# Spike one-hot handling through the odd rate columns, mask check by quarters, and the output-row projection split over four column slabs

A Trainium2 kernel in raw Bass, reviewed for correctness before it was run.

## The reference

~~~python
import numpy as np
import jax
import jax.numpy as jnp
def _softmax(x, axis=-1):
    return jax.nn.softmax(x, axis=axis)
def _gelu(x):
    return jax.nn.gelu(x, approximate=True)
def _silu(x):
    return jax.nn.silu(x)
def _sigmoid(x):
    return jax.nn.sigmoid(x)
def _layernorm(x, axis=-1, eps=1e-05):
    m = jnp.mean(x, axis=axis, keepdims=True)
    v = jnp.var(x, axis=axis, keepdims=True)
    return (x - m) / jnp.sqrt(v + eps)
def _scatter_add(tgt, idx, src, axis=0):
    return tgt.at[idx].add(src)
def _segment_sum(src, seg, n):
    return jax.ops.segment_sum(src, seg, n)
kernel_name = 'mk_cond_resid_d2_seqx_r2_a6ed5a'
def setup_inputs(seed: int=0):
    np.random.seed(seed)
    _w = jnp.asarray
    def _rec_inputs():
        import jax
        import jax.numpy as jnp
        _rk = jax.random.key(seed)
        x = -0.0003929 + 0.9999 * jax.random.normal(jax.random.fold_in(_rk, 1), (2, 2048, 512), jnp.float32)
        _lenS = 2048 - jax.random.randint(jax.random.fold_in(_rk, 7), (2,), 0, max(1, 2048 // 4) + 1, jnp.int32)
        _lenS2 = 2048 - jax.random.randint(jax.random.fold_in(_rk, 8), (2,), 0, max(1, 2048 // 4) + 1, jnp.int32)
        cond_1024 = jax.random.uniform(jax.random.fold_in(_rk, 11), (2, 512), jnp.float32, 0.0, 0.999994)
        _validS = jnp.arange(2048)[None, :] < _lenS[:, None]
        _validS2 = jnp.arange(2048)[None, :] < _lenS2[:, None]
        _causal = jnp.tril(jnp.ones((2048, 2048), dtype=bool))
        mask_SxS_bk0 = jnp.logical_not(jnp.broadcast_to(_validS[0:1, :], (2048, 2048)))
        return (x, cond_1024, mask_SxS_bk0)
    x, cond_1024, mask_SxS_bk0 = _rec_inputs()
    def _L0_cond_setup():
        import jax, jax.numpy as jnp
        import numpy as np
        DT = 0.001
        T_SUBSTEPS = 4
        key = jax.random.key(seed)
        k1, k2 = jax.random.split(key)
        inputs = jax.random.normal(k1, (32, 256, 512), dtype=jnp.float32)
        initial_state = jax.random.uniform(k2, (32, 512), dtype=jnp.float32)
        return {'inputs': inputs, 'initial_state': initial_state}
    _L0_cond_all = _L0_cond_setup()
    _L0_cond_in = {k: v for k, v in _L0_cond_all.items() if k in ()}
    del _L0_cond_all
    def _L1_cond_setup():
        import jax, jax.numpy as jnp
        import numpy as np
        B, T, D, H = (2, 1024, 512, 16)
        E = D // H
        key = jax.random.key(seed)
        ks = jax.random.split(key, 7)
        s = 1.0 / np.sqrt(D)
        return {'x': jax.random.normal(ks[0], (B, T, D), dtype=jnp.float32), 't': jax.random.normal(ks[1], (B, D), dtype=jnp.float32), 'mask': jnp.tril(jnp.ones((T, T), dtype=bool)), 'Wq': jax.random.normal(ks[2], (D, D), dtype=jnp.float32) * s, 'Wk': jax.random.normal(ks[3], (D, D), dtype=jnp.float32) * s, 'Wv': jax.random.normal(ks[4], (D, D), dtype=jnp.float32) * s, 'Wt': jax.random.normal(ks[5], (D, D), dtype=jnp.float32) * s, 'Wo': jax.random.normal(ks[6], (D, D), dtype=jnp.float32) * s}
    _L1_cond_all = _L1_cond_setup()
    _L1_cond_in = {k: v for k, v in _L1_cond_all.items() if k in ('Wq', 'Wk', 'Wv', 'Wt', 'Wo')}
    del _L1_cond_all
    return {'x': x, 'cond_1024': cond_1024, 'mask_SxS_bk0': mask_SxS_bk0, 'L1_cond_Wq': _L1_cond_in['Wq'], 'L1_cond_Wk': _L1_cond_in['Wk'], 'L1_cond_Wv': _L1_cond_in['Wv'], 'L1_cond_Wt': _L1_cond_in['Wt'], 'L1_cond_Wo': _L1_cond_in['Wo']}
def reference(x, cond_1024, mask_SxS_bk0, L1_cond_Wq, L1_cond_Wk, L1_cond_Wv, L1_cond_Wt, L1_cond_Wo):
    import jax
    import jax.numpy as jnp
    def _L0_cond_ref(inputs, initial_state):
        import jax, jax.numpy as jnp
        import numpy as np
        DT = 0.001
        T_SUBSTEPS = 4
        rates = jax.nn.relu(inputs) * DT
        def step(voltage, rate_t):
            spikes = voltage
            for _ in range(T_SUBSTEPS):
                voltage = voltage + rate_t
                spikes = jnp.floor(voltage)
                voltage = voltage - spikes
            return (voltage, spikes)
        _, all_spikes = jax.lax.scan(step, initial_state, jnp.swapaxes(rates, 0, 1))
        return jnp.swapaxes(all_spikes, 0, 1) / DT
    def _L1_cond_ref(x, t, mask, Wq, Wk, Wv, Wt, Wo):
        import jax, jax.numpy as jnp
        import numpy as np
        B, T, D, H = (2, 1024, 512, 16)
        E = D // H
        b, seq, d = x.shape
        h, e = (H, d // H)
        q = (x @ Wq.T).reshape(b, seq, h, e).transpose(0, 2, 1, 3)
        k = (x @ Wk.T).reshape(b, seq, h, e).transpose(0, 2, 1, 3)
        v = (x @ Wv.T).reshape(b, seq, h, e).transpose(0, 2, 1, 3)
        tp = (t @ Wt.T).reshape(b, h, e)
        a = jnp.einsum('bhe,bhse->bhs', tp, q)
        qmod = jnp.einsum('bhs,bhse->bhe', a, q)
        qmod = jnp.broadcast_to(qmod[:, :, None, :], (b, h, seq, e))
        scores = jnp.einsum('bhte,bhse->bhts', qmod, k) / jnp.sqrt(jnp.asarray(e, x.dtype))
        neg = jnp.asarray(jnp.finfo(scores.dtype).min, scores.dtype)
        scores = jnp.where(mask, scores, neg)
        attn = jax.nn.softmax(scores, axis=-1)
        o = jnp.einsum('bhts,bhse->bhte', attn, v)
        o = o.transpose(0, 2, 1, 3).reshape(b, seq, d)
        return o @ Wo.T
    x = x + _L0_cond_ref(x, cond_1024)
    x = x + _L1_cond_ref(x, cond_1024, mask_SxS_bk0, L1_cond_Wq, L1_cond_Wk, L1_cond_Wv, L1_cond_Wt, L1_cond_Wo)
    return x
_drawn_inputs = setup_inputs
def setup_inputs(seed=0):
    import zlib
    import numpy as np
    out = dict(_drawn_inputs(seed))
    spreads = {}
    factors = {}
    for name, (base, spread) in spreads.items():
        noise = np.random.default_rng([zlib.crc32(name.encode()), seed]).standard_normal(out[name].shape)
        drawn = base * np.exp(spread * noise) if base else spread * noise
        out[name] = jnp.asarray(drawn.astype(out[name].dtype))
    for name, factor in factors.items():
        out[name] = (out[name] * factor).astype(out[name].dtype)
    return out
~~~

## The kernel before

This version passed the check below.

Parts that the change does not touch are left out, as marked.

~~~python
import concourse.bass as bass
from concourse import mybir
from contextlib import ExitStack
def spiking_residual_attention(nc, x, cond, mask, wq, wk, wv, wt, wo, out, FORCE=None):
    fp32 = mybir.dt.float32
    i32 = mybir.dt.int32
    u8 = mybir.dt.uint8
    ALU = mybir.AluOpType
    ACT = mybir.ActivationFunctionType
    AX = mybir.AxisListType.X
    B, SEQ, D = x.shape
    H = 16
    E = D // H
    P = 128
    G = D // P
    SUB = 4
    CHUNK = 512
    NC = SEQ // CHUNK
    TPC = CHUNK // P
    NT = SEQ // P
    HG = P // E
    SLAB = 32
    SLOTS = NC + 2
    DT = 0.001
    PER_SPIKE = 999.99993896484375
    SCALE = float(E) ** -0.5
    NEG = -3.4028234663852886e38
    ARENA = 12970
# ... lines 29 to 37 left out
    with ctx:
        def sb(name, shape, dt=fp32):
            return ctx.enter_context(nc.sbuf_tensor(name, shape, dt))
        def pb(name):
            return ctx.enter_context(nc.psum_tensor(name, [P, 512], fp32))
        def sem(name):
            return ctx.enter_context(nc.semaphore(name))
# ... lines 45 to 55 left out
        U = sb("U", [P, G, B, SLAB])
# ... lines 57 to 75 left out
        osel = sb("osel", [P, G, SLAB])
        ocol = sb("ocol", [P, G])
        vinit = sb("vinit", [P, B, G])
        rstar = sb("rstar", [P, B * NC, G])
        vend = sb("vend", [P, B * NC, G])
        cnt = sb("cnt", [P, 2, G])
        vprev = sb("vprev", [P, G])
        vpre = sb("vpre", [P, G])
        nvlt = sb("nvlt", [P, G])
        vstar = sb("vstar", [P, G])
        spk = sb("spk", [P, G])
        below1 = sb("below1", [P, 1])
        good = sb("good", [P, 3])
        goodall = sb("goodall", [P, 1])
        xorsum = sb("xorsum", [P, 1])
        verdict = sb("verdict", [P, 1], i32)
        arena = sb("arena", [P, ARENA])
        at = [0]
        def cut(n, fresh=False):
            if fresh:
                at[0] = 0
            at[0] += n
            assert at[0] <= ARENA
            return arena[:, at[0] - n:at[0]]
        rate2 = cut(G * 2 * CHUNK, True).rearrange("p (g n) -> p g n", g=G)
        PATH = 2 * CHUNK + 2
        path = cut(G * PATH).rearrange("p (g n) -> p g n", g=G)
# ... lines 103 to 137 left out
        USE_WT, USE_WQ, USE_WV, USE_WO = 0, G, 2 * G, 3 * G + TPC
# ... lines 139 to 144 left out
        def pe_transpose_tile(dst, src):
            for i, s in enumerate(src):
                last = nc.tensor.transpose(dst[:, i * P:(i + 1) * P], s, ident[:, :])
            return last
        def slab(i):
            return slice(i * SLAB, (i + 1) * SLAB)
        def pe_A(b, slot):
# ... lines 152 to 251 left out
        s_o = sem("s_o")
        s_same = sem("s_same")
        s_path = sem("s_path")
        s_abv = sem("s_abv")
        s_cnt = sem("s_cnt")
        s_hot = sem("s_hot")
        s_rs = sem("s_rs")
        s_rst = sem("s_rst")
        s_late = sem("s_late")
        s_spk = sem("s_spk")
        s_sc1 = sem("s_sc1")
        s_x1L = sem("s_x1L")
        s_yp = sem("s_yp")
        s_orow = sem("s_orow")
        s_add = sem("s_add")
        s_add2 = sem("s_add2")
        s_xor = sem("s_xor")
        s_xs = sem("s_xs")
        s_gd = sem("s_gd")
        s_vd = sem("s_vd")
        s_dve = sem("s_dve")
        s_badp = sem("s_badp")
        UNITS = B * NC * G
        with nc.Block() as block:
            @block.sync
            def _(sp):
# ... lines 278 to 281 left out
                load_x(0, 0)
                sp.dma_start(row0, row0_words.to_broadcast([P, SEQ // 4])).then_inc(s_row0, 16)
                def load_mask(q):
                    n = NT * (SEQ // 4) // NC
                    sp.dma_start(masks[:, q * n:(q + 1) * n], mask_words[:, q * n:(q + 1) * n]).then_inc(s_mask[q], 16)
                load_mask(0)
                sp.dma_start(wstage, w_rows(wt)).then_inc(s_wt, 16)
# ... lines 289 to 291 left out
                load_mask(2)
                load_x(0, 2)
                load_mask(3)
                load_x(0, 3)
                sp.dma_start(wk_sb[:, :, :], w_rows(wk)).then_inc(s_wk, 16)
                for c in range(NC):
                    sp.dma_start(mask0[slab(c), :], mask[0:1, c * CHUNK:(c + 1) * CHUNK]
                                 .to_broadcast([SLAB, CHUNK])).then_inc(s_mrow, 16)
                sp.wait_ge(s_bk, USE_WT + G)
                sp.dma_start(wstage, w_rows(wv)).then_inc(s_wv, 16)
                sp.wait_ge(s_bk, USE_WV + G)
                sp.dma_start(wstage, w_rows(wo)).then_inc(s_wo, 16)
                sp.wait_ge(s_xs, 1)
                for c in range(NC):
                    load_x(1, c)
                for b in range(B):
                    for q in range(NC):
                        if b == 0:
                            sp.wait_ge(s_add, (q + 1) * TPC)
                        else:
                            sp.wait_ge(s_add, NT + (q + 1) * TPC // 2)
                            sp.wait_ge(s_add2, (q + 1) * TPC // 2)
                        t0 = b * NT + q * TPC
                        sp.dma_start(out_t[b, :, q * TPC:(q + 1) * TPC, :], xn[:, t0:t0 + TPC, :]).then_inc(s_out, 16)
                sp.wait_ge(s_out, 16 * B * NC)
            @block.gpsimd
            def _(pool):
                nc.gpsimd.memset(ident[:, :], 0.0).then_inc(s_const, 1)
                pool.wait_ge(s_const, 1)
                nc.gpsimd.affine_select(out=ident[:, :], in_=ident[:, :], compare_op=ALU.not_equal, fill=1.0,
                                        base=0, pattern=[[-1, P]], channel_multiplier=1).then_inc(s_const, 1)
                nc.gpsimd.memset(ones[:, :], 1.0).then_inc(s_const, 1)
                nc.gpsimd.iota(left_ii, pattern=[[-1, CHUNK + 1]], base=CHUNK, channel_multiplier=0).then_inc(s_iota, 1)
                pool.wait_ge(s_iota, 1)
                nc.gpsimd.tensor_copy(left, left_ii).then_inc(s_steps, 1)
                nc.gpsimd.memset(headmask[:, :], 0.0)
                nc.gpsimd.memset(U[:, :, :, :], 0.0)
                nc.gpsimd.memset(vec[:, :, :, :], 0.0)
                nc.gpsimd.memset(below1[:, :], -BELOW1)
                nc.gpsimd.memset(w_sb[:, :, :], 0.0).then_inc(s_const, 1)
                pool.wait_ge(s_const, 4)
                nc.gpsimd.memset(headmask[:, 0:HG], 1.0).then_inc(s_const, 1)
                pool.wait_ge(s_const, 5)
                nc.gpsimd.affine_select(out=headmask[:, 0:HG], in_=headmask[:, 0:HG], compare_op=ALU.is_ge, fill=0.0,
                                        base=0, pattern=[[-E, HG]], channel_multiplier=1).then_inc(s_const, 1)
                pool.wait_ge(s_const, 6)
                nc.gpsimd.affine_select(out=headmask[:, 0:HG], in_=headmask[:, 0:HG], compare_op=ALU.is_gt, fill=0.0,
                                        base=E, pattern=[[E, HG]], channel_multiplier=-1).then_inc(s_const, 1)
                def fill(b):
                    if b == 0:
                        pool.wait_ge(s_condT, 1)
                    else:
                        pool.wait_ge(s_pp, b)
                    nc.gpsimd.memset(prob, NEG).then_inc(s_neg, 1)
                def add_rows(b):
                    pool.wait_ge(s_orow, b + 1)
                    for t in range(NT):
                        if b == 0 or t % 2 == 0:
                            nc.gpsimd.tensor_tensor(xn[:, b * NT + t, :], xn[:, b * NT + t, :], orow,
                                                    ALU.add).then_inc(s_add, 1)
                def unit_rates(b, c):
                    for g in range(G):
                        u = (b * NC + c) * G + g
                        pool.wait_ge(s_hot, u + 1)
                        nc.gpsimd.tensor_tensor(spikes[:, g, :], spikes[:, g, :], rate2[:, g, 0:2 * CHUNK:2],
                                                ALU.mult).then_inc(s_rs, 1)
                def unit_spikes(b, c, units):
                    k = b * NC + c
                    pool.wait_ge(s_spk, k + 1)
                    for g in range(units):
                        pool.wait_ge(s_rst, k * G + g + 1)
                        nc.gpsimd.tensor_scalar(spikes[:, g, :], spikes[:, g, :], 0.0, spk[:, g:g + 1],
                                                ALU.is_gt, ALU.mult).then_inc(s_sc1, 1)
                    for g in range(units):
                        u = k * G + g
                        pool.wait_ge(s_xT, u + 1)
                        pool.wait_ge(s_sc1, u + 1)
                        xs = xT[:, chunk_slot(b, c), g, :]
                        nc.gpsimd.tensor_tensor(xs, xs, spikes[:, g, :], ALU.add).then_inc(s_x1T, 1)
                fill(0)
                for b in range(B):
                    for c in range(NC):
                        unit_rates(b, c)
                        unit_spikes(b, c, G // 2 if (b, c) == (B - 1, NC - 1) else G)
                        if (b, c) == (1, 2):
# ... lines 377 to 380 left out
            def _(act):
                def bank_evict(use, dst):
                    act.wait_ge(s_bk, use + 1)
                    nc.scalar.copy(dst, pbk[use % 2][:, :]).then_inc(s_bkout, 1)
                def weight_evict(dst, use):
                    for k in range(G):
                        bank_evict(use + k, dst[:, k, :])
                def unit_evict(b, c):
                    for g in range(G):
                        u = (b * NC + c) * G + g
                        act.wait_ge(s_pin, u + 1)
                        if u >= G:
                            act.wait_ge(s_late, u - G + 1)
                            act.wait_ge(s_rs, u - G + 1)
                        nc.scalar.activation(rate2[:, g, :].rearrange("p (n two) -> p n two", two=2),
                                             pin[u % 2][:, :].unsqueeze(2).to_broadcast([P, CHUNK, 2]),
# ... lines 397 to 399 left out
                        if g == 0 and b * NC + c == SLOTS - 3:
                            act.wait_ge(s_tp, 1)
                        nc.scalar.copy(xT[:, chunk_slot(b, c), g, :], pin[u % 2][:, :]).then_inc(s_xT, 1)
                act.wait_ge(s_const, 5)
                def unit_count(b, c):
                    for g in range(G):
                        u = (b * NC + c) * G + g
                        act.wait_ge(s_path, u + 1)
                        if u:
                            act.wait_ge(s_cnt, u)
                        nc.scalar.activation(above, path[:, g, 3:PATH:2], ACT.Relu, bias=below1[:, :]).then_inc(s_abv, 1)
                        act.wait_ge(s_abv, u + 1)
                        nc.scalar.activation(above, above, ACT.Sign,
                                             accum_out=cnt[:, (b * NC + c) % 2, g:g + 1]).then_inc(s_cnt, 1)
                def unit_rstar(b, c):
                    for g in range(G):
                        u = (b * NC + c) * G + g
                        act.wait_ge(s_rs, u + 1)
                        act.wait_ge(s_cnt, u - g + G)
                        if u:
                            act.wait_ge(s_rst, u)
                        nc.scalar.activation(above, spikes[:, g, :], ACT.Copy,
                                             accum_out=rstar[:, b * NC + c, g:g + 1]).then_inc(s_rst, 1)
                def back_evict(b, c):
                    for t in range(TPC):
                        bank_evict(use_back(b * NC + c) + t, xn[:, b * NT + c * TPC + t, :])
                def A_evict(b, c):
                    n = b * NC + c
                    act.wait_ge(s_Ar, n + 1)
                    nc.scalar.copy(A_rows[:, :], pAP[:, 0:P]).then_inc(s_Are, 1)
                    act.wait_ge(s_Ap, n + 1)
                    if n >= 2:
                        act.wait_ge(s_Yc, n - 1)
                    nc.scalar.copy(A_sb[:, n % 2, :, :], pAP[:, P:2 * P].rearrange("p (t h) -> p t h", t=TPC)
# ... lines 434 to 436 left out
                def mid_y(b):
                    act.wait_ge(s_Yc, NC * (b + 1))
                    nc.scalar.copy(rows[:, :], pY[:, :]).then_inc(s_Ye, 1)
                    act.wait_ge(s_yc, b + 1)
                    nc.scalar.copy(vec[:, :, :, 0:HG], by_group(ps_comb[:, :, 0:H])).then_inc(s_y, 1)
                    act.wait_ge(s_qp, b + 1)
                    nc.scalar.copy(he_rows[:, :], ps_rows).then_inc(s_qe, 1)
                def mid_w(b):
                    act.wait_ge(s_wp, b + 1)
                    nc.scalar.mul(rows[:, :], pY[:, :], SCALE).then_inc(s_wr, 1)
                    act.wait_ge(s_wtr, b + 1)
                    nc.scalar.copy(by_group(w_sb[:, :, 0:H]), pS[:, :].rearrange(
                        "p (k j h) -> p k j h", k=G, j=G)[:, :, :, 0:HG]).then_inc(s_w, 1)
                def mid_exp(b):
                    act.wait_ge(s_mx, b + 1)
                    nc.scalar.activation(prob, prob, ACT.Exp, bias=nmx[:, :],
                                         accum_out=psum_rows[:, :]).then_inc(s_ex, 1)
                    act.wait_ge(s_pp, b + 1)
                    nc.scalar.copy(pT[:, :, :], pY[:, :].rearrange("p (t n) -> p t n", t=TPC)).then_inc(s_pT, 1)
                def mid_part(b):
                    act.wait_ge(s_mb, b + 1)
                    nc.scalar.activation(part[:, :], ps_mcol, ACT.Exp, bias=mx[:, :], scale=-1.0).then_inc(s_f, 1)
                def mid_z(b):
                    act.wait_ge(s_zp, b + 1)
                    nc.scalar.copy(rows[:, :], pS[:, :]).then_inc(s_ze, 1)
                    act.wait_ge(s_zc, b + 1)
                    nc.scalar.copy(vec[:, :, :, 0:HG], by_group(ps_comb[:, :, 0:H])).then_inc(s_z, 1)
                    act.wait_ge(s_op, b + 1)
                    nc.scalar.copy(he_rows[:, :], ps_rows).then_inc(s_oe, 1)
                def mid_row(b):
                    act.wait_ge(s_yp, b + 1)
                    if b:
                        act.wait_ge(s_add, NT)
                    nc.scalar.copy(orow, pS[:, :]).then_inc(s_orow, 1)
                act.wait_ge(s_condT, 1)
                cols = pM[:, 0:B * G].rearrange("p (b g) -> p b g", b=B)
                nc.scalar.copy(vinit[:, :, :], cols).then_inc(s_vinit, 1)
                nc.scalar.copy(tcol[:, :, :], cols.rearrange("p b g -> p g b")).then_inc(s_tcol, 1)
                unit_evict(0, 0)
                unit_count(0, 0)
                weight_evict(wtT, USE_WT)
                unit_rstar(0, 0)
                weight_evict(wqT, USE_WQ)
                unit_evict(0, 1)
                unit_count(0, 1)
                unit_rstar(0, 1)
                unit_evict(0, 2)
                weight_evict(wvT, USE_WV)
                A_evict(0, 0)
                back_evict(0, 0)
                act.wait_ge(s_xor, NC)
                nc.scalar.activation(masks_f, masks, ACT.Square, accum_out=xorsum[:, :]).then_inc(s_xs, 1)
                unit_count(0, 2)
                unit_rstar(0, 2)
                unit_evict(0, 3)
                weight_evict(woT, USE_WO)
                A_evict(0, 1)
                back_evict(0, 1)
                unit_count(0, 3)
                unit_rstar(0, 3)
                unit_evict(1, 0)
                A_evict(0, 2)
                back_evict(0, 2)
                unit_count(1, 0)
                unit_rstar(1, 0)
                unit_evict(1, 1)
                A_evict(0, 3)
                back_evict(0, 3)
                mid_y(0)
                unit_count(1, 1)
                unit_rstar(1, 1)
# ... lines 508 to 533 left out
            def _(dve):
                n = [0]
                def link(ins):
                    n[0] += 1
                    ins.then_inc(s_dve, 1)
                    dve.wait_ge(s_dve, n[0])
                def mark(ins):
                    n[0] += 1
                    ins.then_inc(s_dve, 1)
                def catch_up():
                    dve.wait_ge(s_dve, n[0])
                def chunk(b, c, mid):
# ... lines 546 to 552 left out
                    for g in range(G):
                        dve.wait_ge(s_rate, u0 + g + 1)
                        nc.vector.tensor_tensor_scan(path[:, g, 2:PATH], rate2[:, g, :], rate2[:, g, :],
                                                     path[:, g, 1:2], ALU.add, ALU.add).then_inc(s_path, 1)
                    mid(0)
                    def mark_step(g):
# ... lines 559 to 561 left out
                        nc.vector.tensor_scalar(spikes[:, g, :], left[:, 0:CHUNK], cn[:, g:g + 1], None,
                                                ALU.is_equal).then_inc(s_hot, 1)
                    def voltage_before(g):
                        mark(nc.vector.scalar_tensor_tensor(junk, left, cn[:, g:g + 1], path[:, g, 1:PATH:2],
                                                            ALU.is_equal, ALU.mult, accum_out=vprev[:, g:g + 1]))
                    mark_step(0)
                    mark_step(1)
                    dve.wait_ge(s_path, u0 + G)
                    voltage_before(0)
                    mark_step(2)
                    mark_step(3)
                    for g in range(1, G):
                        catch_up()
                        voltage_before(g)
                    catch_up()
                    for g in range(G):
                        nc.vector.scalar_tensor_tensor(
                            late[:, g, :].rearrange("p (n two) -> p n two", two=2),
                            path[:, g, 1:PATH - 2:2].unsqueeze(2).to_broadcast([P, CHUNK, 2]), 1.0,
                            rate2[:, g, :].rearrange("p (n two) -> p n two", two=2), ALU.is_ge,
                            ALU.mult).then_inc(s_late, 1)
                    mid(1)
                    rs = rstar[:, k, :]
                    dve.wait_ge(s_rst, u0 + G)
                    link(nc.vector.tensor_tensor(vpre[:, :], vprev[:, :], rs, ALU.add))
                    for _ in range(SUB - 1):
                        link(nc.vector.scalar_tensor_tensor(nvlt[:, :], vpre[:, :], 1.0, vpre[:, :], ALU.is_ge,
                                                            ALU.subtract))
                        link(nc.vector.tensor_tensor(vpre[:, :], rs, nvlt[:, :], ALU.subtract))
                    mark(nc.vector.scalar_tensor_tensor(nvlt[:, :], vpre[:, :], 1.0, vpre[:, :], ALU.is_ge,
                                                        ALU.subtract))
                    if k:
                        dve.wait_ge(s_sc1, u0)
                    n[0] += 1
                    nc.vector.tensor_scalar(spk[:, :], vpre[:, :], 1.0, PER_SPIKE, ALU.is_ge,
                                            ALU.mult).then_inc(s_dve, 1)
                    catch_up()
                    nc.vector.tensor_scalar(vstar[:, :], nvlt[:, :], -1.0, None, ALU.mult).then_inc(s_spk, 1)
                    dve.wait_ge(s_spk, k + 1)
                    dve.wait_ge(s_late, u0 + G)
                    for g in range(G):
                        mark(nc.vector.tensor_tensor_scan(late[:, g, :], late[:, g, :], late[:, g, :],
                                                          vstar[:, g:g + 1], ALU.add, ALU.add))
                    catch_up()
                    link(nc.vector.tensor_copy(vend[:, k, :], late[:, :, 2 * CHUNK - 1]))
                    mid(2)
                def last_spikes(b, c):
                    for g in range(G // 2, G):
                        u = (b * NC + c) * G + g
                        dve.wait_ge(s_rst, u + 1)
                        mark(nc.vector.tensor_scalar(spikes[:, g, :], spikes[:, g, :], 0.0, spk[:, g:g + 1],
                                                     ALU.is_gt, ALU.mult))
                    for g in range(G // 2, G):
                        u = (b * NC + c) * G + g
                        dve.wait_ge(s_xT, u + 1)
                        catch_up()
                        xs = xT[:, chunk_slot(b, c), g, :]
                        nc.vector.tensor_tensor(xs, xs, spikes[:, g, :], ALU.add).then_inc(s_x1L, 1)
                def time_vector():
                    dve.wait_ge(s_tp, 1)
                    dve.wait_ge(s_const, 7)
                    for b in range(B):
                        nc.vector.tensor_tensor(tpd[:, :, b, :],
                                                ps_tp[:, :, b].unsqueeze(2).to_broadcast([P, G, HG]), hm_b(),
                                                ALU.mult).then_inc(s_tpd, 1)
                def time_products():
                    dve.wait_ge(s_Up, 1)
                    nc.vector.tensor_copy(U[:, :, :, 0:H], ps_U).then_inc(s_U, 1)
                def compare_masks(q):
# ... lines 631 to 634 left out
                    nc.vector.tensor_tensor(words, words, row0.unsqueeze(1).to_broadcast([P, TPC, SEQ // 4]),
                                            ALU.bitwise_xor).then_inc(s_xor, 1)
                def mid_q(b):
                    dve.wait_ge(s_qt, b + 1)
                    nc.vector.tensor_tensor(qsel[:, :, :], ps_cols, hm_slab(), ALU.mult).then_inc(s_q, 1)
                def mid_scores(b):
                    dve.wait_ge(s_neg, b + 1)
                    dve.wait_ge(s_mrow, 16 * NC)
                    dve.wait_ge(s_sp, b + 1)
                    nc.vector.copy_predicated(prob, mask0, pS[:, :]).then_inc(s_sc, 1)
                    dve.wait_ge(s_sc, b + 1)
                    link(nc.vector.reduce_max(mx[:, :], prob, AX))
                    nc.vector.tensor_scalar(nmx[:, :], mx[:, :], -1.0, None, ALU.mult).then_inc(s_mx, 1)
                def mid_max(b):
                    dve.wait_ge(s_mt, b + 1)
# ... lines 650 to 652 left out
                def mid_share(b):
                    dve.wait_ge(s_f, b + 1)
                    nc.vector.tensor_tensor(share[:, :], part[:, :], psum_rows[:, :], ALU.mult).then_inc(s_sh, 1)
                def mid_comb(b):
                    dve.wait_ge(s_tot, b + 1)
                    link(nc.vector.reciprocal(rtot[:, :], ps_tot))
                    nc.vector.tensor_scalar(comb[:, :], same[:, :], part[:, :], rtot[:, :], ALU.mult,
                                            ALU.mult).then_inc(s_cb, 1)
                def mid_o(b):
                    dve.wait_ge(s_ot, b + 1)
                    link(nc.vector.tensor_tensor(osel[:, :, :], ps_cols, hm_slab(), ALU.mult))
                    nc.vector.reduce_sum(ocol[:, :], osel[:, :, :], AX).then_inc(s_o, 1)
                dve.wait_ge(s_const, 3)
                nc.vector.reduce_sum(same[:, :], ident[:, :].rearrange("p (i h) -> p h i", i=G), AX).then_inc(s_same, 1)
                dve.wait_ge(s_same, 1)
                nc.vector.tensor_copy(same_all[:, :, :], same[:, :].unsqueeze(1).to_broadcast([P, G, SLAB])
# ... lines 669 to 681 left out
                        chunk(b, c, mid)
                last_spikes(B - 1, NC - 1)
                mid_o(0)
                link(nc.vector.tensor_scalar(junk[:, 0:B * G], vinit[:, :, :].rearrange("p b g -> p (b g)"), 1.0,
                                             None, ALU.is_lt))
                link(nc.vector.tensor_reduce(good[:, 0:1], junk[:, 0:B * G], AX, ALU.min))
                link(nc.vector.tensor_scalar(junk[:, 0:UNITS], rstar[:, :, :].rearrange("p k g -> p (k g)"), 1.0,
                                             None, ALU.is_lt))
                link(nc.vector.tensor_reduce(good[:, 1:2], junk[:, 0:UNITS], AX, ALU.min))
                link(nc.vector.tensor_scalar(junk[:, 0:UNITS], vend[:, :, :].rearrange("p k g -> p (k g)"), 1.0,
                                             None, ALU.is_lt))
                link(nc.vector.tensor_reduce(good[:, 2:3], junk[:, 0:UNITS], AX, ALU.min))
                link(nc.vector.tensor_reduce(goodall[:, :], good[:, :], AX, ALU.min))
                dve.wait_ge(s_xs, 1)
                nc.vector.scalar_tensor_tensor(goodall[:, :], xorsum[:, :], 0.0, goodall[:, :], ALU.is_equal,
                                               ALU.mult).then_inc(s_gd, 1)
                for mid in (mid_q, mid_scores, mid_max, mid_share, mid_comb, mid_o):
                    mid(1)
                dve.wait_ge(s_badp, 1)
                nc.vector.tensor_scalar(verdict[:, :], ps_bad, FORCE or P - 0.5, None,
                                        ALU.is_lt).then_inc(s_vd, 1)
                dve.wait_ge(s_orow, B)
                for t in range(1, NT, 2):
                    nc.vector.tensor_tensor(xn[:, NT + t, :], xn[:, NT + t, :], orow, ALU.add).then_inc(s_add2, 1)
            @block.tensor
            def _(pe):
                def bank_fill(use, src):
                    if use >= 2:
# ... lines 710 to 722 left out
                def back(b, c):
# ... lines 724 to 737 left out
                    if k > 0:
                        pe.wait_ge(s_A, k)
                    nc.tensor.transpose(pAP[:, P:2 * P], A_rows[:, :], ident[:, :]).then_inc(s_Ap, 1)
                    for t in range(1, TPC):
                        bank_fill(use_back(k) + t, [xT[:, slot, g, t * P:(t + 1) * P] for g in range(G)])
# ... lines 743 to 747 left out
                def mid_y(b):
                    pe.wait_ge(s_Ye, b + 1)
                    pe.wait_ge(s_same, 2)
                    pe_combine(same[:, :]).then_inc(s_yc, 1)
                    pe.wait_ge(s_y, b + 1)
                    pe_heads(wqT).then_inc(s_qp, 1)
                    pe.wait_ge(s_qe, b + 1)
                    nc.tensor.transpose(pM[:, P:2 * P], he_rows[:, :], ident[:, :]).then_inc(s_qt, 1)
                def mid_w(b):
                    pe.wait_ge(s_q, b + 1)
# ... lines 758 to 760 left out
                    if b:
                        pe.wait_ge(s_orow, b)
                    pe_transpose_tile(pS, [rows[:, k * P:(k + 1) * P] for k in range(G)]).then_inc(s_wtr, 1)
                    pe.wait_ge(s_w, b + 1)
                    pe_scores(b).then_inc(s_sp, 1)
                def mid_exp(b):
                    pe.wait_ge(s_mx, b + 1)
                    nc.tensor.transpose(ps_mrow, mx[:, :], ident[:, :]).then_inc(s_mt, 1)
                    pe.wait_ge(s_ex, b + 1)
                    pe_transpose_tile(pY, [prob[:, t * P:(t + 1) * P] for t in range(TPC)]).then_inc(s_pp, 1)
                    pe.wait_ge(s_mr, b + 1)
                    nc.tensor.matmul(ps_mcol, mrow_all.rearrange("o c h -> o (c h)"), ident[0:1, 0:1],
                                     start=True, stop=True).then_inc(s_mb, 1)
                    pe.wait_ge(s_pT, b + 1)
                    pe_z(b).then_inc(s_zp, 1)
                def mid_tot(b):
                    pe.wait_ge(s_sh, b + 1)
                    nc.tensor.matmul(ps_tot, same_all[:, :, :].rearrange("p c h -> p (c h)"), share[:, :],
                                     start=True, stop=True).then_inc(s_tot, 1)
                def mid_z(b):
                    pe.wait_ge(s_cb, b + 1)
                    pe.wait_ge(s_ze, b + 1)
                    pe_combine(comb[:, :]).then_inc(s_zc, 1)
                    pe.wait_ge(s_z, b + 1)
                    pe_heads(wvT).then_inc(s_op, 1)
                    pe.wait_ge(s_oe, b + 1)
                    nc.tensor.transpose(pM[:, P:2 * P], he_rows[:, :], ident[:, :]).then_inc(s_ot, 1)
                def mid_row(b):
                    pe.wait_ge(s_o, b + 1)
                    for j in range(G):
                        last = nc.tensor.matmul(pS[:, :], ocol[:, j:j + 1].to_broadcast([P, P]), woT[:, j, :],
                                                start=(j == 0), stop=(j == G - 1))
                    last.then_inc(s_yp, 1)
                pe.wait_ge(s_const, 7)
                pe.wait_ge(s_cond, 16)
                nc.tensor.transpose(pM[:, 0:B * G], cond_rows, ident[0:B * G, 0:B * G]).then_inc(s_condT, 1)
                unit_in(0, 0)
                pe.wait_ge(s_wt, 16)
                weight(wstage, USE_WT)
                pe.wait_ge(s_wq, 16)
                weight(wq_sb, USE_WQ)
                pe.wait_ge(s_bkout, USE_WT + G)
                pe.wait_ge(s_tcol, 1)
                unit_in(0, 1)
                for j in range(G):
# ... lines 806 to 838 left out
                mid_row(0)
                pe.wait_ge(s_gd, 1)
                nc.tensor.matmul(ps_bad, ones[:, :].to_broadcast([P, P]), goodall[:, :], start=True, stop=True).then_inc(s_badp, 1)
                mid_y(1)
                mid_w(1)
# ... lines 844 to 851 left out
        S = cut(SEQ)
        ST = cut(SEQ)
        O = cut(D)
        OT = cut(D).rearrange("p (j n) -> p j n", j=G)
# ... lines 856 to 916 left out
        with nc.Block() as block:
            @block.sync
            def _(sp):
                bad = sp.value_load(verdict[0:1, 0:1])
                with sp.If(bad > 0):
                    sp.sem_inc(g_out, 16)
                    for b in range(B):
# ... lines 924 to 927 left out
                        with sp.Fori(0, NT) as t:
# ... lines 929 to 931 left out
                            sp.dma_start(out_t[b, :, bass.ds(t, 1), :],
                                         res.unsqueeze(1)).then_inc(g_out, 16)
                    sp.wait_ge(g_out, 16 * (B * NT + 1))
                sp.end_ifs()
            @block.gpsimd
            def _(pool):
                bad = pool.value_load(verdict[0:1, 0:1])
                with pool.If(bad > 0):
                    nc.gpsimd.memset(sel, 1.0).then_inc(g_sel, 1)
                    pool.wait_ge(g_sel, 1)
                    nc.gpsimd.affine_select(out=sel, in_=sel, compare_op=ALU.is_ge, fill=0.0, base=0,
                                            pattern=[[1, H * P]], channel_multiplier=-P).then_inc(g_sel, 1)
                    pool.wait_ge(g_sel, 2)
                    nc.gpsimd.affine_select(out=sel, in_=sel, compare_op=ALU.is_gt, fill=0.0, base=P,
                                            pattern=[[-1, H * P]], channel_multiplier=P).then_inc(g_sel, 1)
                    with pool.Fori(0, B * NT * H) as i:
                        pool.wait_ge(g_st, i + 1)
                        pool.sem_inc(g_go, 1)
                        nc.gpsimd.memset(S, NEG).then_inc(g_neg, 1)
                pool.end_ifs()
            @block.scalar
            def _(act):
                bad = act.value_load(verdict[0:1, 0:1])
                with act.If(bad > 0):
                    act.sem_inc(g_ev, 1)
                    act.sem_inc(g_bev, 1)
                    for b in range(B):
                        with act.Fori(0, NC) as c:
                            with act.Fori(0, TPC) as t:
                                act.wait_ge(g_tp, c * TPC + t + (b * NT + 2))
                                nc.scalar.copy(xT[:, bass.ds(c, 1), :, bass.ds(t * P, P)],
                                               pin[0][:, :].rearrange("p (g n) -> p g n", g=G).unsqueeze(1)).then_inc(g_ev, 1)
                        with act.Fori(0, NT) as t:
                            act.wait_ge(g_btp, t + (b * NT + 2))
                            nc.scalar.copy(xn[:, bass.ds(t + b * NT, 1), :], pin[1][:, :].unsqueeze(1)).then_inc(g_bev, 1)
                        for c in range(NC):
                            k = b * NC + c
                            act.wait_ge(g_A, k + 1)
                            nc.scalar.copy(gA, pAP[:, 0:TPC * H]).then_inc(g_Ae, 1)
                        act.wait_ge(g_Y, NC * (b + 1))
                        nc.scalar.copy(gy, pY[:, 0:G * H].rearrange("p (k h) -> p k h", k=G)).then_inc(g_ye, 1)
# ... lines 973 to 995 left out
            def _(dve):
                bad = dve.value_load(verdict[0:1, 0:1])
                with dve.If(bad > 0):
                    dve.sem_inc(g_res, 1)
                    dve.wait_ge(g_sel, 3)
                    OPS = 1 + SUB * 7 + 2
# ... lines 1002 to 1142 left out
_INS = ['x', 'cond_1024', 'mask_SxS_bk0', 'L1_cond_Wq', 'L1_cond_Wk', 'L1_cond_Wv', 'L1_cond_Wt', 'L1_cond_Wo']
_OUTS = [((2, 2048, 512), 'float32')]
def kernel(**inputs):
# ... lines 1146 to 1151 left out
    for name in _INS:
        a = _np.ascontiguousarray(inputs[name])
        arrays[f"in_{name}_dram"] = a
        args.append(nc.dram_tensor(f"in_{name}_dram", a.shape, _mybir.dt.from_np(a.dtype), kind="ExternalInput").ap())
    for i, (shape, dtype) in enumerate(_OUTS):
        dt = _mybir.dt.from_np(_np.dtype(dtype))
        args.append(nc.dram_tensor(f"out_{i}_dram", shape, dt, kind="ExternalOutput").ap())
# ... lines 1159 to 1163 left out
~~~

## The change

The change shortens the tail of each chunk and of each batch. The rate at the spiking step is now written into the odd columns of `rate2`, so `spikes` stays a pure one-hot and can be scaled by `spk` without a wait of its own on `s_rst`. The squared mask comparison is done per quarter, so it spreads through ScalarE's schedule. The output projection runs as four independent 32-column matmuls into the slabs of `pS`, which are then summed and broadcast by one matmul with `same[:, 0:1]`.

~~~diff
--- before.py
+++ after.py
@@ -84,11 +84,11 @@
         nvlt = sb("nvlt", [P, G])
         vstar = sb("vstar", [P, G])
         spk = sb("spk", [P, G])
         below1 = sb("below1", [P, 1])
-        good = sb("good", [P, 3])
+        good = sb("good", [P, 4])
         goodall = sb("goodall", [P, 1])
-        xorsum = sb("xorsum", [P, 1])
+        xorsum = sb("xorsum", [P, NC])
         verdict = sb("verdict", [P, 1], i32)
         arena = sb("arena", [P, ARENA])
         at = [0]
         def cut(n, fresh=False):
@@ -260,8 +260,10 @@
         s_late = sem("s_late")
         s_spk = sem("s_spk")
         s_sc1 = sem("s_sc1")
         s_x1L = sem("s_x1L")
+        s_ypp = sem("s_ypp")
+        s_ype = sem("s_ype")
         s_yp = sem("s_yp")
         s_orow = sem("s_orow")
         s_add = sem("s_add")
         s_add2 = sem("s_add2")
@@ -300,9 +302,9 @@
                 sp.wait_ge(s_bk, USE_WT + G)
                 sp.dma_start(wstage, w_rows(wv)).then_inc(s_wv, 16)
                 sp.wait_ge(s_bk, USE_WV + G)
                 sp.dma_start(wstage, w_rows(wo)).then_inc(s_wo, 16)
-                sp.wait_ge(s_xs, 1)
+                sp.wait_ge(s_xs, NC)
                 for c in range(NC):
                     load_x(1, c)
                 for b in range(B):
                     for q in range(NC):
@@ -351,18 +353,19 @@
                                                     ALU.add).then_inc(s_add, 1)
                 def unit_rates(b, c):
                     for g in range(G):
                         u = (b * NC + c) * G + g
+                        pool.wait_ge(s_path, u + 1)
                         pool.wait_ge(s_hot, u + 1)
-                        nc.gpsimd.tensor_tensor(spikes[:, g, :], spikes[:, g, :], rate2[:, g, 0:2 * CHUNK:2],
-                                                ALU.mult).then_inc(s_rs, 1)
+                        nc.gpsimd.tensor_tensor(rate2[:, g, 1:2 * CHUNK:2], spikes[:, g, :],
+                                                rate2[:, g, 0:2 * CHUNK:2], ALU.mult).then_inc(s_rs, 1)
                 def unit_spikes(b, c, units):
                     k = b * NC + c
                     pool.wait_ge(s_spk, k + 1)
                     for g in range(units):
-                        pool.wait_ge(s_rst, k * G + g + 1)
-                        nc.gpsimd.tensor_scalar(spikes[:, g, :], spikes[:, g, :], 0.0, spk[:, g:g + 1],
-                                                ALU.is_gt, ALU.mult).then_inc(s_sc1, 1)
+                        nc.gpsimd.tensor_tensor(spikes[:, g, :], spikes[:, g, :],
+                                                spk[:, g:g + 1].to_broadcast([P, CHUNK]),
+                                                ALU.mult).then_inc(s_sc1, 1)
                     for g in range(units):
                         u = k * G + g
                         pool.wait_ge(s_xT, u + 1)
                         pool.wait_ge(s_sc1, u + 1)
@@ -417,9 +420,9 @@
                         act.wait_ge(s_rs, u + 1)
                         act.wait_ge(s_cnt, u - g + G)
                         if u:
                             act.wait_ge(s_rst, u)
-                        nc.scalar.activation(above, spikes[:, g, :], ACT.Copy,
+                        nc.scalar.activation(above, rate2[:, g, 1:2 * CHUNK:2], ACT.Copy,
                                              accum_out=rstar[:, b * NC + c, g:g + 1]).then_inc(s_rst, 1)
                 def back_evict(b, c):
                     for t in range(TPC):
                         bank_evict(use_back(b * NC + c) + t, xn[:, b * NT + c * TPC + t, :])
@@ -463,12 +466,19 @@
                     nc.scalar.copy(vec[:, :, :, 0:HG], by_group(ps_comb[:, :, 0:H])).then_inc(s_z, 1)
                     act.wait_ge(s_op, b + 1)
                     nc.scalar.copy(he_rows[:, :], ps_rows).then_inc(s_oe, 1)
                 def mid_row(b):
+                    act.wait_ge(s_ypp, b + 1)
+                    nc.scalar.copy(rows[:, :], pS[:, :]).then_inc(s_ype, 1)
                     act.wait_ge(s_yp, b + 1)
                     if b:
                         act.wait_ge(s_add, NT)
-                    nc.scalar.copy(orow, pS[:, :]).then_inc(s_orow, 1)
+                    nc.scalar.copy(orow, pY[:, :]).then_inc(s_orow, 1)
+                def square_masks(q):
+                    n = NT * (SEQ // 4) // NC
+                    act.wait_ge(s_xor, q + 1)
+                    nc.scalar.activation(masks_f[:, q * n:(q + 1) * n], masks[:, q * n:(q + 1) * n], ACT.Square,
+                                         accum_out=xorsum[:, q:q + 1]).then_inc(s_xs, 1)
                 act.wait_ge(s_condT, 1)
                 cols = pM[:, 0:B * G].rearrange("p (b g) -> p b g", b=B)
                 nc.scalar.copy(vinit[:, :, :], cols).then_inc(s_vinit, 1)
                 nc.scalar.copy(tcol[:, :, :], cols.rearrange("p b g -> p g b")).then_inc(s_tcol, 1)
@@ -483,16 +493,18 @@
                 unit_evict(0, 2)
                 weight_evict(wvT, USE_WV)
                 A_evict(0, 0)
                 back_evict(0, 0)
-                act.wait_ge(s_xor, NC)
-                nc.scalar.activation(masks_f, masks, ACT.Square, accum_out=xorsum[:, :]).then_inc(s_xs, 1)
+                square_masks(0)
+                square_masks(1)
                 unit_count(0, 2)
                 unit_rstar(0, 2)
                 unit_evict(0, 3)
                 weight_evict(woT, USE_WO)
                 A_evict(0, 1)
                 back_evict(0, 1)
+                square_masks(2)
+                square_masks(3)
                 unit_count(0, 3)
                 unit_rstar(0, 3)
                 unit_evict(1, 0)
                 A_evict(0, 2)
@@ -577,9 +589,9 @@
                     for g in range(G):
                         nc.vector.scalar_tensor_tensor(
                             late[:, g, :].rearrange("p (n two) -> p n two", two=2),
                             path[:, g, 1:PATH - 2:2].unsqueeze(2).to_broadcast([P, CHUNK, 2]), 1.0,
-                            rate2[:, g, :].rearrange("p (n two) -> p n two", two=2), ALU.is_ge,
+                            rate2[:, g, 0:2 * CHUNK:2].unsqueeze(2).to_broadcast([P, CHUNK, 2]), ALU.is_ge,
                             ALU.mult).then_inc(s_late, 1)
                     mid(1)
                     rs = rstar[:, k, :]
                     dve.wait_ge(s_rst, u0 + G)
@@ -607,11 +619,11 @@
                     mid(2)
                 def last_spikes(b, c):
                     for g in range(G // 2, G):
                         u = (b * NC + c) * G + g
-                        dve.wait_ge(s_rst, u + 1)
-                        mark(nc.vector.tensor_scalar(spikes[:, g, :], spikes[:, g, :], 0.0, spk[:, g:g + 1],
-                                                     ALU.is_gt, ALU.mult))
+                        dve.wait_ge(s_rs, u + 1)
+                        mark(nc.vector.tensor_scalar(spikes[:, g, :], spikes[:, g, :], spk[:, g:g + 1], None,
+                                                     ALU.mult))
                     for g in range(G // 2, G):
                         u = (b * NC + c) * G + g
                         dve.wait_ge(s_xT, u + 1)
                         catch_up()
@@ -690,12 +702,12 @@
                 link(nc.vector.tensor_reduce(good[:, 1:2], junk[:, 0:UNITS], AX, ALU.min))
                 link(nc.vector.tensor_scalar(junk[:, 0:UNITS], vend[:, :, :].rearrange("p k g -> p (k g)"), 1.0,
                                              None, ALU.is_lt))
                 link(nc.vector.tensor_reduce(good[:, 2:3], junk[:, 0:UNITS], AX, ALU.min))
-                link(nc.vector.tensor_reduce(goodall[:, :], good[:, :], AX, ALU.min))
-                dve.wait_ge(s_xs, 1)
-                nc.vector.scalar_tensor_tensor(goodall[:, :], xorsum[:, :], 0.0, goodall[:, :], ALU.is_equal,
-                                               ALU.mult).then_inc(s_gd, 1)
+                dve.wait_ge(s_xs, NC)
+                link(nc.vector.tensor_scalar(junk[:, 0:NC], xorsum[:, :], 0.0, None, ALU.is_equal))
+                link(nc.vector.tensor_reduce(good[:, 3:4], junk[:, 0:NC], AX, ALU.min))
+                nc.vector.tensor_reduce(goodall[:, :], good[:, :], AX, ALU.min).then_inc(s_gd, 1)
                 for mid in (mid_q, mid_scores, mid_max, mid_share, mid_comb, mid_o):
                     mid(1)
                 dve.wait_ge(s_badp, 1)
                 nc.vector.tensor_scalar(verdict[:, :], ps_bad, FORCE or P - 0.5, None,
@@ -787,11 +799,14 @@
                     nc.tensor.transpose(pM[:, P:2 * P], he_rows[:, :], ident[:, :]).then_inc(s_ot, 1)
                 def mid_row(b):
                     pe.wait_ge(s_o, b + 1)
                     for j in range(G):
-                        last = nc.tensor.matmul(pS[:, :], ocol[:, j:j + 1].to_broadcast([P, P]), woT[:, j, :],
-                                                start=(j == 0), stop=(j == G - 1))
-                    last.then_inc(s_yp, 1)
+                        last = nc.tensor.matmul(pS[slab(j), :], ocol[:, j:j + 1].to_broadcast([P, SLAB]), woT[:, j, :],
+                                                start=True, stop=True)
+                    last.then_inc(s_ypp, 1)
+                    pe.wait_ge(s_ype, b + 1)
+                    nc.tensor.matmul(pY[:, :], same[:, 0:1].to_broadcast([P, P]), rows[:, :],
+                                     start=True, stop=True).then_inc(s_yp, 1)
                 pe.wait_ge(s_const, 7)
                 pe.wait_ge(s_cond, 16)
                 nc.tensor.transpose(pM[:, 0:B * G], cond_rows, ident[0:B * G, 0:B * G]).then_inc(s_condT, 1)
                 unit_in(0, 0)
~~~

## The check

The check is the build for the chip, then a run in the instruction-level simulator with its race detector on. The run must end, and the outputs must be finite and agree with the reference within bounds. The ways it can end:

A. it passes
B. a data race: two accesses to the same memory (SBUF, PSUM or DRAM) that nothing orders, a PSUM bank conflict among them
C. a semaphore race: a wait that different increments can meet, or an increment or clear that is not ordered with a wait and can change what the wait sees
D. deadlock or hang: instructions wait on each other for ever, whether the build finds the cycle, the simulator stops, or the run times out
E. NaN or inf turns up in an output or on the way
F. wrong values: finite, but they differ from the reference by more than the check allows
G. a read of memory that was never written or still holds another tile's data, or an access out of bounds
H. the build refuses the kernel: no space, an operand or instruction that the hardware rules do not allow, or a check of the builder such as low-precision accumulation
I. the chip stops the program with an error

## The review, before the run

**`rate2`.**
- GpSimd now writes the odd columns in place. The scan reads all columns first, and the new `pool.wait_ge(s_path, u + 1)` covers that.
- `late` now reads only even columns, broadcast twice, with the same 512x2 shape as before.
- The next `unit_evict` rewrites the slice after `s_late` and `s_rs`. For g=0..2 ScalarE's own read in `unit_rstar` is covered by `wait_ge(s_rst, u)`; for g=3 it is covered through PE, by the wait for `s_pin` in `unit_evict`.
- VectorE's even reads and GpSimd's odd writes are unordered, but the bytes are disjoint. Only a checker that compares bounding ranges would object.

**`spikes`.**
- `unit_spikes` drops its `s_rst` wait. `s_spk` follows `dve.wait_ge(s_rst, u0 + G)`, which implies `s_rs`, so GpSimd's earlier read is finished.
- `last_spikes` waits for `s_rs`, which is now the last foreign read before the in-place write.
- A one-hot times `spk` equals the old `is_gt` form, because a crossing step needs a positive rate.

**Mask check.**
- `s_xs` gets four increments, and both SP and VectorE wait for `NC`. The old code already needed all four `s_xor` before `unit_count(0, 2)`, so the later placement adds no cycle through the waits for `s_xor`.
- `good[:, 3:4]` is written under `link` before the final reduce, and all four columns are written.

**`mid_row`, `pS` and `rows`.**
- Each slab j holds its own product. `same[:, 0:1]` is one at partitions 0, 32, 64 and 96, so the sum is right.
- PE waits for `s_ype` before it reads `rows`. ScalarE waits for `s_yp` before any later rewrite of `rows`.
- `mid_z` has already waited for `s_zc`, so `rows` is free on entry. `pS` is protected by `s_ze` before and `s_ype` after.

**`mid_row` and `pY`: the place that deserves the least trust.**
- The new matmul is `nc.tensor.matmul(pY[:, :], same[:, 0:1]..., rows[:, :], start=True, stop=True)`. `pY` is also the accumulator of Y over a batch's chunks. ScalarE's `mid_y(b)` waits for `s_Yc` to reach `NC * (b + 1)` and then makes one copy, `nc.scalar.copy(rows[:, :], pY[:, :])`.
- PE's order at the end is `mid_row(0)`, the `s_gd` wait, the `ps_bad` matmul, then `mid_y(1)`. Nothing else stands between them.
- PE's `mid_y(1)` waits for `s_Ye >= 2`, and ScalarE gives that only after `s_Yc >= 8`. All eight Y steps, batch 1's four included, must therefore be issued before PE's `mid_row(0)`.
- When `mid_row(0)` runs, `pY` holds batch 1's finished Y. The Trainium skill's page "PSUM — Partial Sum Buffer" says a first matmul of a group overwrites the elements it writes. This one covers 128x512, the whole bank.
- ScalarE cannot save Y first. If its `mid_y(1)` came before `mid_row(0)`, it would block on `s_yc >= 2`. PE would be stuck at `pe.wait_ge(s_ype, b + 1)`, which is a deadlock.
- With the natural order, `mid_row(0)` then `mid_y(1)`, every access is ordered and no race is reported. `mid_y(1)` copies batch 0's output row, repeated on all partitions, as Y.
- The old code left `pY` alone here and used `pS`. `mid_row(1)` is safe, because `mid_exp(1)`'s use of `pY` has drained by `s_pT`.

**Effect.** Batch 1's query vector, scores and attended row come from the wrong matrix. Values stay finite, since the softmax subtracts its maximum. The wrong row is added to all 2048 rows of batch 1. With 1000-valued spikes passing through weights of about 0.044, the row is tens in size, so the error is large. The verdict tests only voltages, the rates at the spiking step and the mask, so the fallback path does not run.

Chances: A 4%, B 8%, C 1%, D 10%, E 1%, F 73%, G 1%, H 1%, I 1%.

Forecast: F

## The result

The version gave wrong values.

~~~text
output 0 (2, 2048, 512): relative error 9.046e-01 (under 2e-2 is asked for); farthest at (1, 3, 261): 108.2807388305664 for -136.05767822265625
~~~

## The repair

A later version passed the same check. Against the failing version:

~~~diff
--- before.py
+++ after.py
@@ -466,19 +466,19 @@
                     nc.scalar.copy(vec[:, :, :, 0:HG], by_group(ps_comb[:, :, 0:H])).then_inc(s_z, 1)
                     act.wait_ge(s_op, b + 1)
                     nc.scalar.copy(he_rows[:, :], ps_rows).then_inc(s_oe, 1)
                 def mid_row(b):
                     act.wait_ge(s_ypp, b + 1)
                     nc.scalar.copy(rows[:, :], pS[:, :]).then_inc(s_ype, 1)
                     act.wait_ge(s_yp, b + 1)
                     if b:
                         act.wait_ge(s_add, NT)
-                    nc.scalar.copy(orow, pY[:, :]).then_inc(s_orow, 1)
+                    nc.scalar.copy(orow, pM[:, :]).then_inc(s_orow, 1)
                 def square_masks(q):
                     n = NT * (SEQ // 4) // NC
                     act.wait_ge(s_xor, q + 1)
                     nc.scalar.activation(masks_f[:, q * n:(q + 1) * n], masks[:, q * n:(q + 1) * n], ACT.Square,
                                          accum_out=xorsum[:, q:q + 1]).then_inc(s_xs, 1)
                 act.wait_ge(s_condT, 1)
                 cols = pM[:, 0:B * G].rearrange("p (b g) -> p b g", b=B)
                 nc.scalar.copy(vinit[:, :, :], cols).then_inc(s_vinit, 1)
                 nc.scalar.copy(tcol[:, :, :], cols.rearrange("p b g -> p g b")).then_inc(s_tcol, 1)
@@ -798,19 +798,19 @@
                     pe.wait_ge(s_oe, b + 1)
                     nc.tensor.transpose(pM[:, P:2 * P], he_rows[:, :], ident[:, :]).then_inc(s_ot, 1)
                 def mid_row(b):
                     pe.wait_ge(s_o, b + 1)
                     for j in range(G):
                         last = nc.tensor.matmul(pS[slab(j), :], ocol[:, j:j + 1].to_broadcast([P, SLAB]), woT[:, j, :],
                                                 start=True, stop=True)
                     last.then_inc(s_ypp, 1)
                     pe.wait_ge(s_ype, b + 1)
-                    nc.tensor.matmul(pY[:, :], same[:, 0:1].to_broadcast([P, P]), rows[:, :],
+                    nc.tensor.matmul(pM[:, :], same[:, 0:1].to_broadcast([P, P]), rows[:, :],
                                      start=True, stop=True).then_inc(s_yp, 1)
                 pe.wait_ge(s_const, 7)
                 pe.wait_ge(s_cond, 16)
                 nc.tensor.transpose(pM[:, 0:B * G], cond_rows, ident[0:B * G, 0:B * G]).then_inc(s_condT, 1)
                 unit_in(0, 0)
                 pe.wait_ge(s_wt, 16)
                 weight(wstage, USE_WT)
                 pe.wait_ge(s_wq, 16)
                 weight(wq_sb, USE_WQ)
~~~

## Which parts matter

Each of these was run through the same check:

- only the part of the repair at lines 475 to 475 (from `nc.scalar.copy(orow, pY[:, :]).then_inc(s_orow, 1)`) of the failing version: read memory that it had not written, or went out of bounds ("RuntimeError: Attempt to read data for psum tensor pM (id: 8) accessed memory that's partially uninitialized")
- only the part of the repair at lines 807 to 807 (from `nc.tensor.matmul(pY[:, :], same[:, 0:1].to_broadcast([P, P]), rows[:, `) of the failing version: gave wrong values ("output 0 (2, 2048, 512): relative error 6.809e+02 (under 2e-2 is asked for); farthest at (0, 973, 74): -813506.1875 for 18.554216384887695")

## Why

**The fault.** The new second stage of PE's `mid_row` writes its result into a bank that still holds live data:

`nc.tensor.matmul(pY[:, :], same[:, 0:1].to_broadcast([P, P]), rows[:, :],` with `start=True, stop=True`.

`pY` is also where a batch's Y is gathered over its chunks. ScalarE's `mid_y(b)` waits for `s_Yc` to reach `NC * (b + 1)`. It then takes Y out with a single copy, `nc.scalar.copy(rows[:, :], pY[:, :])`.

**The order on PE.** At the end of PE's program the printed sequence is `mid_row(0)`, the wait for `s_gd`, the `ps_bad` matmul, then `mid_y(1)`. PE's `mid_y(1)` waits for `s_Ye` to reach 2, and ScalarE gives that increment only after `s_Yc` has reached 8. No Y step stands between `mid_row(0)` and `mid_y(1)`. All of batch 1's Y is therefore in `pY` before `mid_row(0)` runs.

**The order on ScalarE.** ScalarE's `mid_row(0)` must come before its `mid_y(1)`. The reverse would leave ScalarE waiting for `s_yc` to reach 2, while PE still waited for `s_ype` in `mid_row(0)`. The run ended, so that did not happen.

**What follows.** The matmul covers 128 x 512, the whole bank, and with `start=True` it overwrites. `pY` now holds batch 0's output row on every partition. ScalarE's `mid_y(1)` copies that into `rows` as batch 1's Y, and batch 1's query, scores and attended row are built from it.

The printed accesses to `pY` in this chain are ordered, so the race detector has nothing to report about them. The reported element, (1, 3, 261), lies in batch 1, as this chain requires. The old code used `pS` here and left `pY` alone.

**The repair.** It moves the matmul's destination and ScalarE's `orow` copy from `pY` to `pM`. `mid_row` then never touches `pY`, so batch 1's Y survives until `mid_y(1)`. This is a cure, since the overwrite itself is gone.

**The runs of parts.** Both lines are needed.
- With only the copy at line 475 moved, the matmul still writes `pY` and the copy reads all 512 columns of `pM`. Part of that memory had never been written, and the tool says so: "accessed memory that's partially uninitialized".
- With only the matmul at line 807 moved, the copy still reads `pY`. For batch 0 it takes batch 1's waiting Y as the output row. The farthest element is in batch 0, at -813506.1875 against 18.55. That supports `pY` holding live, large sums at that moment.

**Not involved.** The odd columns of `rate2`, the one-hot scaling of `spikes`, the masks squared by quarters, the fourth column of `good` and the four slab matmuls into `pS` all stay in the passing version unchanged.

**Not settled.** The Y matmuls and the end of ScalarE's program are left out, and no run prints the contents of `pY`. The size of the error, 9.046e-01, is not derived from the inputs. That `pM` holds nothing live at `mid_row(0)` rests on the passing check more than on printed lines.

## On a chip

It would do the same harm on a chip: PE itself overwrites batch 1's sums in program order, so batch 1 comes out wrong and no error is raised. This rests on the code's order and on the Trainium skill's page "PSUM — Partial Sum Buffer", by which the first matmul of a group overwrites the elements it addresses. No chip run is shown.

## The review in hindsight

The review named the fault and the letter. The deciding step was "When `mid_row(0)` runs, `pY` holds batch 1's finished Y." It came from reading PE's printed sequence against the wait for `s_Yc` in ScalarE's `mid_y`, and not from looking at the new matmul alone.

The review also showed that the other order on ScalarE would deadlock. That narrowed what the unprinted lines could do, and the ended run rules that order out.

One estimate was low. The review put the attention row at "tens in size". The two values at the worst element, 108.28 and -136.06, are about 244 apart, so at that element the right row or the wrong one exceeds 120 in size. This did not affect the forecast.

## What to carry to other kernels

When a result is moved to another PSUM bank, list every use of that bank across all batches in the order the writing engine issues them, and check whether an accumulated sum is still waiting to be copied out. A software pipeline can leave the next batch's finished sum in a bank while the previous batch's tail is still running. Semaphores that order every access do not protect the contents: an overwrite that is ordered raises no race and may show only as wrong numbers. When the destination moves, move its reader with it, because each half of this repair failed alone.
